# Router phase: normalise, transpose and evacuate loop re-pipelined two chunks deep, with the first two chunks peeled

A Trainium2 kernel in raw Bass, reviewed for correctness before it was run.

## The reference

~~~python
import numpy as np
import jax
import jax.numpy as jnp
def _softmax(x, axis=-1):
    return jax.nn.softmax(x, axis=axis)
def _gelu(x):
    return jax.nn.gelu(x, approximate=True)
def _silu(x):
    return jax.nn.silu(x)
def _sigmoid(x):
    return jax.nn.sigmoid(x)
def _layernorm(x, axis=-1, eps=1e-05):
    m = jnp.mean(x, axis=axis, keepdims=True)
    v = jnp.var(x, axis=axis, keepdims=True)
    return (x - m) / jnp.sqrt(v + eps)
def _scatter_add(tgt, idx, src, axis=0):
    return tgt.at[idx].add(src)
def _segment_sum(src, seg, n):
    return jax.ops.segment_sum(src, seg, n)
kernel_name = 'mk_xattn_ffn_d2_seqx_r8_610894'
def setup_inputs(seed: int=0):
    np.random.seed(seed)
    _w = jnp.asarray
    def _rec_inputs():
        import jax
        import jax.numpy as jnp
        _rk = jax.random.key(seed)
        x = 7.22e-05 + 1 * jax.random.normal(jax.random.fold_in(_rk, 1), (32, 128, 128), jnp.float32)
        _lenS = 128 - jax.random.randint(jax.random.fold_in(_rk, 7), (32,), 0, max(1, 128 // 4) + 1, jnp.int32)
        _lenS2 = 128 - jax.random.randint(jax.random.fold_in(_rk, 8), (32,), 0, max(1, 128 // 4) + 1, jnp.int32)
        _ctx_1024P = jax.random.normal(jax.random.fold_in(_rk, 11), (32, 16, 128), jnp.float32)
        _ctx_1024c = jax.random.dirichlet(jax.random.fold_in(_rk, 511), 0.3 * jnp.ones((16,), jnp.float32), (32, 128))
        _ctx_1024t = jnp.einsum('bsk,bkd->bsd', _ctx_1024c, _ctx_1024P)
        _ctx_1024t = _ctx_1024t * jax.lax.rsqrt(jnp.mean(jnp.square(_ctx_1024t)) + 1e-12) * 0.953939
        ctx_1024 = 4.13588e-05 + 0.999923 * (_ctx_1024t + 0.3 * jax.random.normal(jax.random.fold_in(_rk, 611), (32, 128, 128), jnp.float32))
        return (x, ctx_1024)
    x, ctx_1024 = _rec_inputs()
    def _L0_xattn_setup():
        import jax, jax.numpy as jnp
        import numpy as np
        import math
        EMB = 128
        HEADS = 16
        HEAD_DIM = EMB // HEADS
        key = jax.random.key(seed)
        ks = jax.random.split(key, 11)
        B, S = (4, 256)
        s = 1.0 / math.sqrt(EMB)
        return {'query': jax.random.normal(ks[0], (B, S, EMB), jnp.float32), 'key': jax.random.normal(ks[1], (B, S, EMB), jnp.float32), 'value': jax.random.normal(ks[2], (B, S, EMB), jnp.float32), 'Wq': jax.random.normal(ks[3], (EMB, EMB), jnp.float32) * s, 'bq': jax.random.normal(ks[4], (EMB,), jnp.float32) * s, 'Wk': jax.random.normal(ks[5], (EMB, EMB), jnp.float32) * s, 'bk': jax.random.normal(ks[6], (EMB,), jnp.float32) * s, 'Wv': jax.random.normal(ks[7], (EMB, EMB), jnp.float32) * s, 'bv': jax.random.normal(ks[8], (EMB,), jnp.float32) * s, 'Wo': jax.random.normal(ks[9], (EMB, EMB), jnp.float32) * s, 'bo': jax.random.normal(ks[10], (EMB,), jnp.float32) * s}
    _L0_xattn_all = _L0_xattn_setup()
    _L0_xattn_in = {k: v for k, v in _L0_xattn_all.items() if k in ('Wq', 'bq', 'Wk', 'bk', 'Wv', 'bv', 'Wo', 'bo')}
    del _L0_xattn_all
    def _L0_ffn_setup():
        import jax, jax.numpy as jnp
        import numpy as np
        from jax import lax
        B, S, D = (4, 256, 128)
        E = 8
        K = 2
        F = 408
        NORM_TOPK = True
        key = jax.random.key(seed)
        ks = jax.random.split(key, 8)
        sd = 0.02
        return {'x': jax.random.normal(ks[0], (B, S, D), jnp.float32), 'gate_w': jax.random.normal(ks[1], (E, D), jnp.float32) * sd, 'gate_b': jnp.zeros((E,), jnp.float32), 'up_w': jax.random.normal(ks[2], (E, F, D), jnp.float32) * sd, 'up_b': jnp.zeros((E, F), jnp.float32), 'gp_w': jax.random.normal(ks[3], (E, F, D), jnp.float32) * sd, 'gp_b': jnp.zeros((E, F), jnp.float32), 'down_w': jax.random.normal(ks[4], (E, D, F), jnp.float32) * sd, 'down_b': jnp.zeros((E, D), jnp.float32)}
    _L0_ffn_all = _L0_ffn_setup()
    _L0_ffn_in = {k: v for k, v in _L0_ffn_all.items() if k in ('gate_w', 'gate_b', 'up_w', 'up_b', 'gp_w', 'gp_b', 'down_w', 'down_b')}
    del _L0_ffn_all
    def _L1_xattn_setup():
        import jax, jax.numpy as jnp
        import numpy as np
        D_MODEL = 128
        N_HEADS = 16
        D_KEYS = D_MODEL // N_HEADS
        key = jax.random.key(seed)
        ks = jax.random.split(key, 11)
        B, L, S = (2, 256, 256)
        inp = {'queries': jax.random.normal(ks[0], (B, L, D_MODEL), dtype=jnp.float32), 'keys': jax.random.normal(ks[1], (B, S, D_MODEL), dtype=jnp.float32), 'values': jax.random.normal(ks[2], (B, S, D_MODEL), dtype=jnp.float32), 'Wq': jax.random.normal(ks[3], (D_MODEL, D_MODEL), dtype=jnp.float32) / np.sqrt(D_MODEL), 'bq': jax.random.normal(ks[4], (D_MODEL,), dtype=jnp.float32) / np.sqrt(D_MODEL), 'Wk': jax.random.normal(ks[5], (D_MODEL, D_MODEL), dtype=jnp.float32) / np.sqrt(D_MODEL), 'bk': jax.random.normal(ks[6], (D_MODEL,), dtype=jnp.float32) / np.sqrt(D_MODEL), 'Wv': jax.random.normal(ks[7], (D_MODEL, D_MODEL), dtype=jnp.float32) / np.sqrt(D_MODEL), 'bv': jax.random.normal(ks[8], (D_MODEL,), dtype=jnp.float32) / np.sqrt(D_MODEL), 'Wo': jax.random.normal(ks[9], (D_MODEL, D_MODEL), dtype=jnp.float32) / np.sqrt(D_MODEL), 'bo': jax.random.normal(ks[10], (D_MODEL,), dtype=jnp.float32) / np.sqrt(D_MODEL)}
        return inp
    _L1_xattn_all = _L1_xattn_setup()
    _L1_xattn_in = {k: v for k, v in _L1_xattn_all.items() if k in ('Wq', 'bq', 'Wk', 'bk', 'Wv', 'bv', 'Wo', 'bo')}
    del _L1_xattn_all
    def _L1_ffn_setup():
        import jax, jax.numpy as jnp
        import numpy as np
        TOP_K = 2
        key = jax.random.key(seed)
        k0, k1, k2, k3, k4 = jax.random.split(key, 5)
        B, S, H, I, E = (1, 512, 128, 256, 8)
        hidden_states = jax.random.normal(k0, (B, S, H), dtype=jnp.float32)
        wg = jax.random.normal(k1, (E, H), dtype=jnp.float32) * 0.02
        w1 = jax.random.normal(k2, (E, I, H), dtype=jnp.float32) * 0.02
        w3 = jax.random.normal(k3, (E, I, H), dtype=jnp.float32) * 0.02
        w2 = jax.random.normal(k4, (E, H, I), dtype=jnp.float32) * 0.02
        return {'hidden_states': hidden_states, 'wg': wg, 'w1': w1, 'w3': w3, 'w2': w2}
    _L1_ffn_all = _L1_ffn_setup()
    _L1_ffn_in = {k: v for k, v in _L1_ffn_all.items() if k in ('wg', 'w1', 'w3', 'w2')}
    del _L1_ffn_all
    return {'x': x, 'ctx_1024': ctx_1024, 'L0_xattn_Wq': _L0_xattn_in['Wq'], 'L0_xattn_bq': _L0_xattn_in['bq'], 'L0_xattn_Wk': _L0_xattn_in['Wk'], 'L0_xattn_bk': _L0_xattn_in['bk'], 'L0_xattn_Wv': _L0_xattn_in['Wv'], 'L0_xattn_bv': _L0_xattn_in['bv'], 'L0_xattn_Wo': _L0_xattn_in['Wo'], 'L0_xattn_bo': _L0_xattn_in['bo'], 'L0_ffn_gate_w': _L0_ffn_in['gate_w'], 'L0_ffn_gate_b': _L0_ffn_in['gate_b'], 'L0_ffn_up_w': _L0_ffn_in['up_w'], 'L0_ffn_up_b': _L0_ffn_in['up_b'], 'L0_ffn_gp_w': _L0_ffn_in['gp_w'], 'L0_ffn_gp_b': _L0_ffn_in['gp_b'], 'L0_ffn_down_w': _L0_ffn_in['down_w'], 'L0_ffn_down_b': _L0_ffn_in['down_b'], 'L1_xattn_Wq': _L1_xattn_in['Wq'], 'L1_xattn_bq': _L1_xattn_in['bq'], 'L1_xattn_Wk': _L1_xattn_in['Wk'], 'L1_xattn_bk': _L1_xattn_in['bk'], 'L1_xattn_Wv': _L1_xattn_in['Wv'], 'L1_xattn_bv': _L1_xattn_in['bv'], 'L1_xattn_Wo': _L1_xattn_in['Wo'], 'L1_xattn_bo': _L1_xattn_in['bo'], 'L1_ffn_wg': _L1_ffn_in['wg'], 'L1_ffn_w1': _L1_ffn_in['w1'], 'L1_ffn_w3': _L1_ffn_in['w3'], 'L1_ffn_w2': _L1_ffn_in['w2']}
def reference(x, ctx_1024, L0_xattn_Wq, L0_xattn_bq, L0_xattn_Wk, L0_xattn_bk, L0_xattn_Wv, L0_xattn_bv, L0_xattn_Wo, L0_xattn_bo, L0_ffn_gate_w, L0_ffn_gate_b, L0_ffn_up_w, L0_ffn_up_b, L0_ffn_gp_w, L0_ffn_gp_b, L0_ffn_down_w, L0_ffn_down_b, L1_xattn_Wq, L1_xattn_bq, L1_xattn_Wk, L1_xattn_bk, L1_xattn_Wv, L1_xattn_bv, L1_xattn_Wo, L1_xattn_bo, L1_ffn_wg, L1_ffn_w1, L1_ffn_w3, L1_ffn_w2):
    import jax
    import jax.numpy as jnp
    def _L0_xattn_ref(query, key, value, Wq, bq, Wk, bk, Wv, bv, Wo, bo):
        import jax, jax.numpy as jnp
        import numpy as np
        import math
        EMB = 128
        HEADS = 16
        HEAD_DIM = EMB // HEADS
        B, S, _ = query.shape
        q = query @ Wq.T + bq
        k = key @ Wk.T + bk
        v = value @ Wv.T + bv
        q = q.reshape(B, S, HEADS, HEAD_DIM).transpose(0, 2, 1, 3)
        k = k.reshape(B, S, HEADS, HEAD_DIM).transpose(0, 2, 1, 3)
        v = v.reshape(B, S, HEADS, HEAD_DIM).transpose(0, 2, 1, 3)
        scale = 1.0 / math.sqrt(EMB)
        scores = jnp.einsum('bhqd,bhkd->bhqk', q, k) * scale
        probs = jax.nn.softmax(scores, axis=-1)
        out = jnp.einsum('bhqk,bhkd->bhqd', probs, v)
        out = out.transpose(0, 2, 1, 3).reshape(B, S, EMB)
        return out @ Wo.T + bo
    def _L0_ffn_ref(x, gate_w, gate_b, up_w, up_b, gp_w, gp_b, down_w, down_b):
        import jax, jax.numpy as jnp
        import numpy as np
        from jax import lax
        B, S, D = (4, 256, 128)
        E = 8
        K = 2
        F = 408
        NORM_TOPK = True
        bs, slen, dim = x.shape
        xf = x.reshape(-1, dim)
        N = xf.shape[0]
        scores = jax.nn.softmax(xf @ gate_w.T + gate_b, axis=-1)
        top_w, top_idx = lax.top_k(scores, K)
        if NORM_TOPK:
            top_w = top_w / (top_w.sum(-1, keepdims=True) + 1e-20)
        comb = jnp.zeros((N, E), xf.dtype).at[jnp.arange(N)[:, None], top_idx].add(top_w)
        def step(acc, p):
            uw, ub, gw, gb, dw, db, w = p
            h = jax.nn.silu((xf @ gw.T + gb) * (xf @ uw.T + ub))
            return (acc + w[:, None] * (h @ dw.T + db), None)
        y0 = jnp.zeros_like(xf)
        y, _ = lax.scan(step, y0, (up_w, up_b, gp_w, gp_b, down_w, down_b, comb.T))
        return y.reshape(bs, slen, dim)
    def _L1_xattn_ref(queries, keys, values, Wq, bq, Wk, bk, Wv, bv, Wo, bo):
        import jax, jax.numpy as jnp
        import numpy as np
        D_MODEL = 128
        N_HEADS = 16
        D_KEYS = D_MODEL // N_HEADS
        B, L, _ = queries.shape
        S = keys.shape[1]
        H, E = (N_HEADS, D_KEYS)
        scale = E ** (-0.5)
        q = (queries @ Wq.T + bq).reshape(B, L, H, E)
        k = (keys @ Wk.T + bk).reshape(B, S, H, E)
        v = (values @ Wv.T + bv).reshape(B, S, H, E)
        scores = jnp.einsum('blhe,bshe->bhls', q, k)
        attn = jax.nn.softmax(scores * scale, axis=-1)
        out = jnp.einsum('bhls,bshe->blhe', attn, v).reshape(B, L, H * E)
        return out @ Wo.T + bo
    def _L1_ffn_ref(hidden_states, wg, w1, w3, w2):
        import jax, jax.numpy as jnp
        import numpy as np
        TOP_K = 2
        orig_shape = hidden_states.shape
        H = orig_shape[-1]
        E = wg.shape[0]
        x = hidden_states.reshape(-1, H)
        router_logits = x @ wg.T
        probs = jax.nn.softmax(router_logits, axis=-1)
        topk_w, topk_idx = jax.lax.top_k(probs, TOP_K)
        topk_w = topk_w / jnp.sum(topk_w, axis=-1, keepdims=True)
        expert_w = jnp.sum(jax.nn.one_hot(topk_idx, E, dtype=x.dtype) * topk_w[..., None], axis=1)
        h1 = jnp.einsum('th,eih->tei', x, w1)
        h3 = jnp.einsum('th,eih->tei', x, w3)
        y = jnp.einsum('tei,ehi->teh', jax.nn.silu(h1) * h3, w2)
        out = jnp.einsum('te,teh->th', expert_w, y)
        return out.reshape(orig_shape)
    x = x + _L0_xattn_ref(_layernorm(x, axis=-1), ctx_1024, ctx_1024, L0_xattn_Wq, L0_xattn_bq, L0_xattn_Wk, L0_xattn_bk, L0_xattn_Wv, L0_xattn_bv, L0_xattn_Wo, L0_xattn_bo)
    x = x + _L0_ffn_ref(_layernorm(x, axis=-1), L0_ffn_gate_w, L0_ffn_gate_b, L0_ffn_up_w, L0_ffn_up_b, L0_ffn_gp_w, L0_ffn_gp_b, L0_ffn_down_w, L0_ffn_down_b)
    x = x + _L1_xattn_ref(_layernorm(x, axis=-1), ctx_1024, ctx_1024, L1_xattn_Wq, L1_xattn_bq, L1_xattn_Wk, L1_xattn_bk, L1_xattn_Wv, L1_xattn_bv, L1_xattn_Wo, L1_xattn_bo)
    x = x + _L1_ffn_ref(_layernorm(x, axis=-1), L1_ffn_wg, L1_ffn_w1, L1_ffn_w3, L1_ffn_w2)
    return x
_drawn_inputs = setup_inputs
def setup_inputs(seed=0):
    import zlib
    import numpy as np
    out = dict(_drawn_inputs(seed))
    spreads = {'L0_ffn_gate_b': (0.0, 0.1),
     'L0_ffn_up_b': (0.0, 0.8),
     'L0_ffn_gp_b': (0.0, 0.8),
     'L0_ffn_down_b': (0.0, 0.1)}
    factors = {'L0_xattn_bq': 8.0,
     'L0_xattn_bk': 8.0,
     'L0_ffn_up_w': 8.0,
     'L0_ffn_gp_w': 8.0,
     'L0_ffn_down_w': 8.0,
     'L1_xattn_bq': 3.901,
     'L1_xattn_bk': 8.0,
     'L1_ffn_wg': 8.0,
     'L1_ffn_w1': 8.0,
     'L1_ffn_w3': 8.0,
     'L1_ffn_w2': 8.0}
    for name, (base, spread) in spreads.items():
        noise = np.random.default_rng([zlib.crc32(name.encode()), seed]).standard_normal(out[name].shape)
        drawn = base * np.exp(spread * noise) if base else spread * noise
        out[name] = jnp.asarray(drawn.astype(out[name].dtype))
    for name, factor in factors.items():
        out[name] = (out[name] * factor).astype(out[name].dtype)
    return out
~~~

## The kernel before

This version passed the check below.

Parts that the change does not touch are left out, as marked.

~~~python
from contextlib import ExitStack
import concourse.bass as bass
from concourse import mybir
F32 = mybir.dt.float32
ALU = mybir.AluOpType
ACT = mybir.ActivationFunctionType
AX_X = mybir.AxisListType.X
P = 128
D = 128
HEADS = 16
HD = D // HEADS
QUADS = 4
GROUPS = HEADS // QUADS
SLOT = 32
EXPERTS = 8
EPS = 1e-5
def need(engine, semaphore, count):
    if not isinstance(count, int) or count > 0:
        engine.wait_ge(semaphore, count)
def build_program(nc, t):
    B = t["x"].shape[0]
    NCH = B // 4
    CH = 4 * P
    with ExitStack() as ctx:
        def sb(name, shape):
            return ctx.enter_context(nc.sbuf_tensor(name, shape, F32))
        banks = [ctx.enter_context(nc.psum_tensor(f"bank{i}", [P, 512], F32)) for i in range(8)]
        X = sb("X", [P, B, D])
        XT = sb("XT", [D, B, P])
# ... lines 30 to 34 left out
        QB = sb("QB", [P, 2, GROUPS, QUADS, P])
        KB = sb("KB", [P, 2, GROUPS, QUADS, P])
        def load_constants():
            with ExitStack() as sems:
                loaded = sems.enter_context(nc.semaphore("loaded_const"))
                zeroed = sems.enter_context(nc.semaphore("ident_zeroed"))
                with nc.Block() as block:
# ... lines 42 to 46 left out
                    def _(pool):
                        nc.gpsimd.memset(QB[:], 0.0)
                        nc.gpsimd.memset(KB[:], 0.0)
                        nc.gpsimd.memset(minus_half[:], -0.5)
                        nc.gpsimd.memset(ident[:], 0.0).then_inc(zeroed, 1)
                        pool.wait_ge(zeroed, 1)
                        nc.gpsimd.affine_select(out=ident[:], in_=ident[:], compare_op=ALU.not_equal, fill=1.0,
                                                base=0, pattern=[[-1, P]], channel_multiplier=1)
        def layer_norm_stats(tag):
            with ExitStack() as inner:
                stats = inner.enter_context(nc.sbuf_tensor(f"stats_{tag}", [P, B, 6], F32))
                half = inner.enter_context(nc.sbuf_tensor(f"half_{tag}", [P, 3, B], F32))
                stats_done = inner.enter_context(nc.semaphore(f"stats_done_{tag}"))
                aggr_done = inner.enter_context(nc.semaphore(f"aggr_done_{tag}"))
                eps_done = inner.enter_context(nc.semaphore(f"eps_done_{tag}"))
                with nc.Block() as block:
                    @block.vector
                    def _(dve):
                        with dve.Fori(0, B) as b:
                            nc.vector.bn_stats(stats[:, b, :], X[:, b, :]).then_inc(stats_done, 1)
                        dve.wait_ge(stats_done, B)
                        V = nc.vector
                        mean_e, mean_o, sq_e, sq_o = (stats[:, :, k] for k in (1, 4, 2, 5))
                        V.tensor_tensor(half[:, 0, :], mean_e, mean_o, ALU.add).then_inc(aggr_done, 1)
                        V.tensor_tensor(half[:, 1, :], mean_e, mean_o, ALU.subtract).then_inc(aggr_done, 1)
                        V.tensor_tensor(half[:, 2, :], sq_e, sq_o, ALU.add).then_inc(aggr_done, 1)
                        dve.wait_ge(aggr_done, 3)
                        V.tensor_scalar(mean[:], half[:, 0, :], 0.5, None, ALU.mult).then_inc(aggr_done, 1)
                        V.scalar_tensor_tensor(half[:, 1, :], half[:, 1, :], 0.25, half[:, 1, :], ALU.mult,
                                               ALU.mult).then_inc(aggr_done, 1)
                        dve.wait_ge(aggr_done, 5)
                        V.scalar_tensor_tensor(rstd[:], half[:, 2, :], 1.0 / D, half[:, 1, :], ALU.mult,
# ... lines 79 to 86 left out
        def attention(layer):
            tag = f"L{layer}"
            scale = (1.0 / D ** 0.5) if layer == 0 else HD ** -0.5
            with ExitStack() as inner:
                def isb(name, shape):
                    return inner.enter_context(nc.sbuf_tensor(f"{name}_{tag}", shape, F32))
                def sem(name):
                    return inner.enter_context(nc.semaphore(f"{name}_{tag}"))
# ... lines 95 to 102 left out
                C = isb("C", [P, 2, D])
                XN = isb("XN", [P, 2, D])
                XB = isb("XB", [P, 2, D])
                XCT = isb("XCT", [D, 2, 2, P])
                QS = isb("QS", [P, 2, GROUPS, P])
                QA = isb("QA", [P, 2, GROUPS, P])
                KS = isb("KS", [P, 2, GROUPS, P])
                VA = isb("VA", [P, 2, HEADS, SLOT])
                NM = isb("NM", [P, 2, GROUPS, P])
                MX = isb("MX", [P, 2, HEADS])
                E = isb("E", [P, GROUPS, QUADS, P])
                OS = isb("OS", [P, 2, GROUPS, P])
                RD = isb("RD", [P, 2, HEADS])
                ON = isb("ON", [P, 2, D])
                ONT = isb("ONT", [D, 2, P])
# ... lines 118 to 133 left out
                out_done, x_done = sem("out_done"), sem("x_done")
                def pipeline(engine, step):
                    for n in range(-1, 4):
                        step(n, n % 2, n <= B - 2, n >= 0, n >= 1, n >= 2)
# ... lines 138 to 144 left out
                with nc.Block() as block:
                    @block.sync
                    def _(sp):
# ... lines 148 to 164 left out
                        def step_and_context(n, p, front, mid, back, tail):
                            step(n, p, front, mid, back, tail)
                            if not isinstance(n, int) or 0 <= n + 3 < B and n >= -1:
                                sp.wait_ge(t_done, n + 2)
                                sp.dma_start(C[:, 1 - p, :], context(n + 3)).then_inc(ctx_in[1 - p], 16)
                        def context(n):
# ... lines 171 to 191 left out
                    def _(pe):
                        pe.wait_ge(params_in, 8 * 16)
                        pe.wait_ge(fill_done, 3)
                        def weigh(m, q, g):
# ... lines 196 to 198 left out
                            for i in range(QUADS):
                                mm = nc.tensor.matmul(bank_o[SLOT * i:SLOT * i + SLOT, P * g:P * g + P],
                                                      VA[:, q, QUADS * g + i, :], E[:, g, i, :],
                                                      start=True, stop=True)
                            if g == GROUPS - 1:
                                mm.then_inc(pv_done, 1)
                        def step(n, p, front, mid, back, tail):
                            q = 1 - p
                            if mid:
                                pe.wait_ge(q_ready, n + 1)
                                pe.wait_ge(kb_in[p], 4 * loads(n, p))
                                for g in range(GROUPS):
                                    need(pe, max_done, 4 * n + g - 1)
                                    nc.tensor.matmul(bank_s[g % 2][:], QS[:, p, g, :], KB[:, p, g, :, :],
                                                     start=True, stop=True).then_inc(s_done, 1)
                            if front:
                                pe.wait_ge(xn_ready, n + 2)
                                pe.wait_ge(ctx_in[q], loads(n + 1, q))
                                need(pe, x_done, n - 2)
                                nc.tensor.transpose(bank_t[:, 0:P], XN[:, q, :], ident[:])
                                nc.tensor.transpose(bank_t[:, P:2 * P], C[:, q, :], ident[:]).then_inc(t_done, 1)
                            if tail:
                                pe.wait_ge(os_ready, n - 1)
                                need(pe, k_ready, n + 1) if mid else None
                                for g in range(GROUPS):
                                    mm = nc.tensor.transpose(bank_k[:, P * g:P * g + P], OS[:, p, g, :], ident[:])
                                mm.then_inc(ot_done, 1)
                            if mid:
                                pe.wait_ge(nm_ready, n + 1)
                                for g in range(GROUPS):
                                    mm = nc.tensor.matmul(bank_q[:, P * g:P * g + P], NM[:, p, g, :], ident[:],
                                                          start=True, stop=True)
                                mm.then_inc(mt_done, 1)
                            if back:
                                pe.wait_ge(v_ready, n)
                                pe.wait_ge(qb_in[q], 4 * loads(n - 1, q))
                                for g in range(GROUPS):
                                    need(pe, exp_done, 4 * (n - 1) + g - 1)
                                    nc.tensor.matmul(bank_st[g % 2][:], KS[:, q, g, :], QB[:, q, g, :, :],
                                                     start=True, stop=True).then_inc(st_done, 1)
                                    if g >= 1:
                                        weigh(n - 1, q, g - 1)
                                weigh(n - 1, q, GROUPS - 1)
                            if tail:
                                pe.wait_ge(on_ready, n - 1)
                                if front:
                                    pe.wait_ge(xct_ready, n + 2)
                                nc.tensor.transpose(bank_t[:, 0:P], ON[:, p, :], ident[:]).then_inc(ont_done, 1)
                            if front:
                                pe.wait_ge(xct_ready, n + 2)
                                for g in range(GROUPS):
                                    mm = nc.tensor.matmul(bank_k[:, P * g:P * g + P], wk[:, g, :], XCT[:, q, 1, :],
                                                          start=True, stop=True)
                                mm.then_inc(k_done, 1)
                                if tail:
                                    pe.wait_ge(ont_ready, n - 1)
                                nc.tensor.matmul(bank_t[:, 0:P], XCT[:, q, 1, :], wv[:],
                                                 start=True, stop=True).then_inc(v_done, 1)
                                if mid:
                                    pe.wait_ge(qa_ready, n + 1)
                                for g in range(GROUPS):
                                    mm = nc.tensor.matmul(bank_q[:, P * g:P * g + P], wq[:, g, :], XCT[:, q, 0, :],
                                                          start=True, stop=True)
                                mm.then_inc(q_done, 1)
                            if tail:
                                pe.wait_ge(ont_ready, n - 1)
                                if front:
                                    pe.wait_ge(v_ready, n + 2)
                                nc.tensor.matmul(bank_t[:, 0:P], ONT[:, p, :], wo[:],
                                                 start=True, stop=True).then_inc(out_done, 1)
                        pipeline(pe, step)
                    @block.scalar
                    def _(act):
                        def step(n, p, front, mid, back, tail):
                            q = 1 - p
                            if front:
                                act.wait_ge(t_done, n + 2)
                                need(act, q_done, n)
                                nc.scalar.activation(XCT[:, q, :, :], bank_t[:, 0:2 * P].rearrange("p (a b) -> p a b", a=2),
                                                     ACT.Copy).then_inc(xct_ready, 1)
                            if back:
                                for g in range(GROUPS):
                                    act.wait_ge(st_done, 4 * (n - 1) + g + 1)
                                    if g == 0:
                                        need(act, pv_done, n - 1)
                                    nc.scalar.activation(E[:, g, :, :], bank_st[g % 2][:].rearrange("p (i k) -> p i k", i=QUADS),
                                                         ACT.Exp, scale=scale).then_inc(exp_done, 1)
                                act.wait_ge(pv_done, n)
                                need(act, ot_done, n - 2)
                                nc.scalar.activation(OS[:, q, :, :], bank_o[:].rearrange("p (g k) -> p g k", g=GROUPS),
                                                     ACT.Copy).then_inc(os_ready, 1)
                            if tail:
                                act.wait_ge(ont_done, n - 1)
                                need(act, out_done, n - 3)
                                nc.scalar.activation(ONT[:, p, :], bank_t[:, 0:P], ACT.Copy).then_inc(ont_ready, 1)
                        pipeline(act, step)
                    @block.vector
                    def _(dve):
                        dve.wait_ge(params_in, 8 * 16)
                        dve.wait_ge(fill_done, 3)
                        def step(n, p, front, mid, back, tail):
                            q = 1 - p
                            if front:
                                need(dve, t_done, n)
                                nc.vector.tensor_scalar(XN[:, q, :], X[:, n + 1, :], mean[:, bass.ds(n + 1, 1)],
                                                        rstd[:, bass.ds(n + 1, 1)], ALU.subtract,
                                                        ALU.mult).then_inc(xn_ready, 1)
                            if mid:
                                for g in range(GROUPS):
                                    dve.wait_ge(s_done, 4 * n + g + 1)
                                    nc.vector.tensor_reduce(MX[:, p, QUADS * g:QUADS * g + QUADS],
                                                            bank_s[g % 2][:].rearrange("p (i k) -> p i k", i=QUADS),
                                                            AX_X, ALU.max).then_inc(max_done, 1)
                                dve.wait_ge(max_done, 4 * n + 4)
                                need(dve, mt_done, n - 1)
                                nc.vector.tensor_scalar(NM[:, p, :, HD:P:SLOT],
                                                        MX[:, p, :].rearrange("p (g i) -> p g i", g=GROUPS),
                                                        -1.0, None, ALU.mult).then_inc(nm_ready, 1)
                            if tail:
                                dve.wait_ge(ot_done, n - 1)
                                outs = bank_k[:].rearrange("p (h c) -> p h c", c=SLOT)
                                nc.vector.reciprocal(RD[:, p, :].rearrange("p (h o) -> p h o", o=1),
                                                     outs[:, :, HD:HD + 1]).then_inc(rd_ready, 1)
                                dve.wait_ge(rd_ready, n - 1)
                                need(dve, ont_done, n - 3)
                                nc.vector.tensor_tensor(ON[:, p, :].rearrange("p (h d) -> p h d", h=HEADS),
                                                        outs[:, :, 0:HD],
                                                        RD[:, p, :].unsqueeze(2).to_broadcast([P, HEADS, HD]),
                                                        ALU.mult).then_inc(on_ready, 1)
                            if mid:
                                dve.wait_ge(mt_done, n + 1)
                                if not isinstance(n, int) or n >= 2:
                                    dve.wait_ge(qb_in[p], 4 * loads(n - 2, p))
                                nc.vector.tensor_tensor(QA[:, p, :, :], bank_q[:].rearrange("p (g k) -> p g k", g=GROUPS),
                                                        QS[:, p, :, :], ALU.add).then_inc(qa_ready, 1)
                            if front:
                                dve.wait_ge(k_done, n + 2)
                                need(dve, pv_done, n)
                                if back:
                                    dve.wait_ge(kb_in[q], 4 * loads(n - 1, q))
                                nc.vector.tensor_tensor(KS[:, q, :, :], bank_k[:].rearrange("p (g k) -> p g k", g=GROUPS),
                                                        bk[:].unsqueeze(2).to_broadcast([P, GROUPS, P]),
                                                        ALU.add).then_inc(k_ready, 1)
                                dve.wait_ge(v_done, n + 2)
                                nc.vector.tensor_tensor(VA[:, q, :, 0:HD], bank_t[:, 0:P].rearrange("p (h d) -> p h d", h=HEADS),
                                                        bv[:].rearrange("p (h d) -> p h d", h=HEADS),
                                                        ALU.add).then_inc(v_ready, 1)
                                dve.wait_ge(q_done, n + 2)
                                need(dve, s_done, 4 * n)
                                need(dve, qa_ready, n)
                                nc.vector.tensor_tensor(QS[:, q, :, :], bank_q[:].rearrange("p (g k) -> p g k", g=GROUPS),
                                                        bq[:].unsqueeze(2).to_broadcast([P, GROUPS, P]),
                                                        ALU.add).then_inc(q_ready, 1)
                            if tail:
                                dve.wait_ge(out_done, n - 1)
                                dve.wait_ge(xb_ready, n - 1)
                                nc.vector.tensor_tensor(X[:, n - 2, :], bank_t[:, 0:P], XB[:, p, :],
                                                        ALU.add).then_inc(x_done, 1)
                        pipeline(dve, step)
        def route(layer):
            tag = f"R{layer}"
            with ExitStack() as inner:
                def isb(name, shape):
                    return inner.enter_context(nc.sbuf_tensor(f"{name}_{tag}", shape, F32))
                def sem(name):
                    return inner.enter_context(nc.semaphore(f"{name}_{tag}"))
                gate = isb("gate", [D, EXPERTS])
                gate_b = isb("gate_b", [P, EXPERTS])
                XN = isb("XN", [P, 2, 4, D])
                LG = isb("LG", [P, B, EXPERTS])
                PR = isb("PR", [P, B, EXPERTS])
                T1 = isb("T1", [P, B, EXPERTS])
                T2 = isb("T2", [P, B, EXPERTS])
                T3 = isb("T3", [P, B, EXPERTS])
                R1 = isb("R1", [P, B])
                V1 = isb("V1", [P, B])
                V2 = isb("V2", [P, B])
                KEEP = isb("KEEP", [P, B, EXPERTS])
                bank_t, bank_l = banks[0:2], banks[2]
                params_in = sem("params_in")
                xn_ready, t_done, xt_ready = sem("xn_ready"), sem("t_done"), sem("xt_ready")
                lg_done, chain, exp_in, exp_out = sem("lg_done"), sem("chain"), sem("exp_in"), sem("exp_out")
                keep_ready = sem("keep_ready")
                with nc.Block() as block:
                    @block.sync
                    def _(sp):
                        sp.dma_start(gate[:], t[f"L{layer}_gateT"]).then_inc(params_in, 16)
                        sp.dma_start(gate_b[:], t["L0_gateB"]).then_inc(params_in, 16)
                    @block.gpsimd
                    def _(pool):
                        nc.gpsimd.memset(KEEP[:, :, 1:EXPERTS], 1.0)
                        nc.gpsimd.memset(KEEP[:, :, 0:1], 0.0).then_inc(keep_ready, 1)
                    @block.tensor
                    def _(pe):
                        pe.wait_ge(params_in, 32)
                        with pe.Fori(0, NCH // 2) as j:
                            for u in range(2):
                                pe.wait_ge(xn_ready, (2 * j + u) * 4 + 4)
                                for k in range(4):
                                    mm = nc.tensor.transpose(bank_t[u][:, P * k:P * k + P], XN[:, u, k, :], ident[:])
                                mm.then_inc(t_done, 1)
                                pe.wait_ge(xt_ready, 2 * j + u + 1)
                        for b in range(B):
                            mm = nc.tensor.matmul(bank_l[:, EXPERTS * b:EXPERTS * b + EXPERTS], XT[:, b, :], gate[:],
                                                  start=True, stop=True)
                        mm.then_inc(lg_done, 1)
                    @block.scalar
                    def _(act):
                        with act.Fori(0, NCH // 2) as j:
                            for u in range(2):
                                c = 2 * j + u
                                act.wait_ge(t_done, c + 1)
                                act.nop()
                                nc.scalar.activation(XT[:, bass.ds(4 * c, 4), :], bank_t[u][:].rearrange("p (k c) -> p k c", k=4),
                                                     ACT.Copy).then_inc(xt_ready, 1)
                        act.wait_ge(exp_in, 1)
                        nc.scalar.activation(PR[:], LG[:], ACT.Exp).then_inc(exp_out, 1)
                    @block.vector
                    def _(dve):
                        with dve.Fori(0, NCH // 2) as j:
                            for u in range(2):
                                c = 2 * j + u
                                for k in range(4):
                                    if k == 0:
                                        dve.wait_ge(t_done, c)
                                    nc.vector.tensor_scalar(XN[:, u, k, :], X[:, 4 * c + k, :],
                                                            mean[:, bass.ds(4 * c + k, 1)],
                                                            rstd[:, bass.ds(4 * c + k, 1)], ALU.subtract,
                                                            ALU.mult).then_inc(xn_ready, 1)
                        count = [0]
                        def then(ins):
                            count[0] += 1
                            ins.then_inc(chain, 1)
                            dve.wait_ge(chain, count[0])
                        V = nc.vector
                        def wide(a):
                            return a[:].unsqueeze(2).to_broadcast([P, B, EXPERTS])
                        dve.wait_ge(params_in, 32)
                        dve.wait_ge(keep_ready, 1)
                        dve.wait_ge(lg_done, 1)
                        logits = bank_l[:, 0:B * EXPERTS].rearrange("p (b e) -> p b e", e=EXPERTS)
                        if layer == 0:
                            then(V.tensor_tensor(T1[:], logits, gate_b[:].unsqueeze(1).to_broadcast([P, B, EXPERTS]), ALU.add))
                        else:
                            then(V.tensor_copy(T1[:], logits))
                        then(V.tensor_reduce(R1[:], T1[:], AX_X, ALU.max))
                        V.tensor_tensor(LG[:], T1[:], wide(R1), ALU.subtract).then_inc(exp_in, 1)
                        dve.wait_ge(exp_out, 1)
                        then(V.tensor_reduce(R1[:], PR[:], AX_X, ALU.add))
                        then(V.reciprocal(V1[:], R1[:]))
                        then(V.tensor_tensor(T1[:], PR[:], wide(V1), ALU.mult))
                        then(V.tensor_reduce(V1[:], T1[:], AX_X, ALU.max))
                        then(V.tensor_tensor(T2[:], T1[:], wide(V1), ALU.is_equal))
                        then(V.tensor_tensor_scan(T3[:].rearrange("p b e -> p (b e)"), KEEP[:].rearrange("p b e -> p (b e)"),
                                                  T2[:].rearrange("p b e -> p (b e)"), 0.0, ALU.mult, ALU.add))
                        then(V.scalar_tensor_tensor(T2[:], T3[:], 1.0, T2[:], ALU.is_equal, ALU.mult))
                        then(V.scalar_tensor_tensor(PR[:], T2[:], -2.0, T1[:], ALU.mult, ALU.add))
                        then(V.tensor_reduce(V2[:], PR[:], AX_X, ALU.max))
                        then(V.tensor_tensor(LG[:], PR[:], wide(V2), ALU.is_equal))
                        then(V.tensor_tensor_scan(T3[:].rearrange("p b e -> p (b e)"), KEEP[:].rearrange("p b e -> p (b e)"),
                                                  LG[:].rearrange("p b e -> p (b e)"), 0.0, ALU.mult, ALU.add))
                        then(V.scalar_tensor_tensor(LG[:], T3[:], 1.0, LG[:], ALU.is_equal, ALU.mult))
                        then(V.tensor_tensor(T2[:], T2[:], LG[:], ALU.add))
                        then(V.tensor_tensor(V1[:], V1[:], V2[:], ALU.add))
                        if layer == 0:
                            then(V.tensor_scalar(V1[:], V1[:], 1e-20, None, ALU.add))
                        then(V.reciprocal(V2[:], V1[:]))
                        then(V.tensor_tensor(T1[:], T1[:], T2[:], ALU.mult))
                        then(V.tensor_tensor(comb[:], T1[:], wide(V2), ALU.mult))
        def experts(layer):
            tag = f"F{layer}"
            tiles, F = (4, 102) if layer == 0 else (2, 128)
            KD = F + 1 if layer == 0 else F
            with ExitStack() as inner:
                def isb(name, shape):
                    return inner.enter_context(nc.sbuf_tensor(f"{name}_{tag}", shape, F32))
                def sem(name):
                    return inner.enter_context(nc.semaphore(f"{name}_{tag}"))
# ... lines 477 to 481 left out
                GS = isb("GS", [P, 2, CH])
                HP = isb("HP", [P, 2, CH])
                H = isb("H", [P, 2, tiles, CH])
# ... lines 485 to 491 left out
                NT = EXPERTS * tiles
                n_params = 5 if layer == 0 else 3
                with nc.Block() as block:
# ... lines 495 to 503 left out
                    def _(pool):
                        nc.gpsimd.memset(H[:], 1.0).then_inc(ones_done, 1)
                    @block.tensor
                    def _(pe):
                        pe.wait_ge(params_in, 16 * n_params)
                        pe.wait_ge(ones_done, 1)
                        def down(c, e, base):
# ... lines 511 to 515 left out
                            for k in range(4):
                                for j in range(tiles):
                                    K = KD if j == 0 else F
                                    mm = nc.tensor.matmul(bank_y[e % 2][:, P * k:P * k + P],
                                                          H[0:K, e % 2, j, P * k:P * k + P], dw[0:K, e, j, :],
                                                          start=(j == 0), stop=(j == tiles - 1))
                            mm.then_inc(y_done, 1)
                        def chunk(c, base):
                            xs = XT[:, bass.ds(4 * c, 4), :]
                            for e in range(EXPERTS):
                                for j in range(tiles):
                                    m = e * tiles + j
                                    first = isinstance(base, int) and base == 0
                                    if m >= 2 or not first:
                                        pe.wait_ge(gs_ready, base * NT + m - 1)
                                    nc.tensor.matmul(bank_g[m % 2][0:F, :], gw[:, e, j, :], xs,
                                                     start=True, stop=True).then_inc(g_done, 1)
                                    if m >= 2 or not first:
                                        pe.wait_ge(hp_ready, base * NT + m - 1)
                                    nc.tensor.matmul(bank_u[m % 2][0:F, :], uw[:, e, j, :], xs,
                                                     start=True, stop=True).then_inc(u_done, 1)
                                if e >= 1:
                                    down(c, e - 1, base)
                            down(c, EXPERTS - 1, base)
                        chunk(0, 0)
                        with pe.Fori(1, NCH) as c:
                            chunk(c, c)
                    @block.scalar
                    def _(act):
                        if layer == 0:
                            act.wait_ge(params_in, 16 * n_params)
                        act.wait_ge(ones_done, 1)
                        def chunk(c, base):
                            first = isinstance(base, int) and base == 0
                            for m in range(NT + 1):
                                if m < NT:
                                    act.wait_ge(g_done, base * NT + m + 1)
                                    if m >= 2 or not first:
                                        act.wait_ge(hp_ready, base * NT + m - 1)
                                    if layer == 0:
                                        nc.scalar.activation(GS[0:F, m % 2, :], bank_g[m % 2][0:F, :], ACT.Identity,
# ... lines 557 to 560 left out
                                if layer == 0 and m >= 1:
                                    k = m - 1
                                    e, j = k // tiles, k % tiles
                                    act.wait_ge(hp_ready, base * NT + k + 1)
                                    if j == 0 and (e >= 2 or not first):
                                        act.wait_ge(y_done, base * EXPERTS + e - 1)
                                    nc.scalar.activation(H[0:F, e % 2, j, :], HP[0:F, k % 2, :],
                                                         ACT.Silu).then_inc(h_ready, 1)
                        chunk(0, 0)
                        with act.Fori(1, NCH) as c:
                            chunk(c, c)
                    @block.vector
                    def _(dve):
                        if layer == 0:
                            dve.wait_ge(params_in, 16 * n_params)
                        dve.wait_ge(ones_done, 1)
                        def update(c, e, base):
                            dve.wait_ge(y_done, base * EXPERTS + e + 1)
                            for k in range(4):
                                if k == 0 and not (isinstance(base, int) and base == 0 and e == 0):
                                    dve.wait_ge(x_done, base * EXPERTS + e)
                                ins = nc.vector.scalar_tensor_tensor(
                                    X[:, 4 * c + k, :], bank_y[e % 2][:, P * k:P * k + P],
                                    comb[:, 4 * c + k, e:e + 1], X[:, 4 * c + k, :], ALU.mult, ALU.add)
                            ins.then_inc(x_done, 1)
                        def chunk(c, base):
                            first = isinstance(base, int) and base == 0
                            for m in range(NT):
# ... lines 589 to 591 left out
                                if layer == 0:
                                    if m >= 2 or not first:
                                        dve.wait_ge(h_ready, base * NT + m - 1)
                                    nc.vector.scalar_tensor_tensor(HP[0:F, m % 2, :], bank_u[m % 2][0:F, :],
                                                                   ub[:, m:m + 1], GS[0:F, m % 2, :], ALU.add,
                                                                   ALU.mult).then_inc(hp_ready, 1)
                                else:
                                    if j == 0 and (e >= 2 or not first):
                                        dve.wait_ge(y_done, base * EXPERTS + e - 1)
                                    nc.vector.tensor_tensor(H[0:F, e % 2, j, :], bank_u[m % 2][0:F, :],
                                                            GS[0:F, m % 2, :], ALU.mult).then_inc(hp_ready, 1)
                                if e >= 1 and j == tiles - 1:
                                    update(c, e - 1, base)
                            update(c, EXPERTS - 1, base)
                        chunk(0, 0)
                        with dve.Fori(1, NCH) as c:
                            chunk(c, c)
        def store():
            with ExitStack() as sems:
                stored = sems.enter_context(nc.semaphore("stored"))
# ... lines 612 to 624 left out
def _layouts(inputs):
# ... lines 626 to 651 left out
    for n, g, u, dn, tiles in ((0, "L0_ffn_gp_w", "L0_ffn_up_w", "L0_ffn_down_w", 4),
                               (1, "L1_ffn_w1", "L1_ffn_w3", "L1_ffn_w2", 2)):
        F = a[g].shape[1] // tiles
# ... lines 655 to 666 left out
def kernel(**inputs):
# ... lines 668 to 673 left out
    for name, a in _layouts(inputs).items():
        arrays[f"in_{name}"] = a
        tensors[name] = nc.dram_tensor(f"in_{name}", a.shape, _mybir.dt.from_np(a.dtype), kind="ExternalInput").ap()
    shape = inputs["x"].shape
    tensors["out"] = nc.dram_tensor("out_x", shape, F32, kind="ExternalOutput").ap()
# ... lines 679 to 682 left out
~~~

## The change

The router's first loop normalises four batch rows per chunk on the Vector engine, transposes them on the Tensor engine and copies them to `XT` on the Scalar engine. Previously the Tensor engine stopped after each chunk until the Scalar engine had emptied the bank, so the two halves of `XN` and the two banks of `bank_t` gave little overlap. The change lets each engine run ahead until it would reuse a buffer from two chunks earlier. A shared `chunks` helper unrolls chunks 0 and 1, where no reuse wait is needed, and loops over the rest.

~~~diff
--- before.py
+++ after.py
@@ -378,8 +378,14 @@
                 params_in = sem("params_in")
                 xn_ready, t_done, xt_ready = sem("xn_ready"), sem("t_done"), sem("xt_ready")
                 lg_done, chain, exp_in, exp_out = sem("lg_done"), sem("chain"), sem("exp_in"), sem("exp_out")
                 keep_ready = sem("keep_ready")
+                def chunks(engine, chunk):
+                    for c in range(2):
+                        chunk(c, c)
+                    with engine.Fori(0, (NCH - 2) // 2) as j:
+                        for u in range(2):
+                            chunk(2 * j + 2 + u, u)
                 with nc.Block() as block:
                     @block.sync
                     def _(sp):
                         sp.dma_start(gate[:], t[f"L{layer}_gateT"]).then_inc(params_in, 16)
@@ -390,42 +396,39 @@
                         nc.gpsimd.memset(KEEP[:, :, 0:1], 0.0).then_inc(keep_ready, 1)
                     @block.tensor
                     def _(pe):
                         pe.wait_ge(params_in, 32)
-                        with pe.Fori(0, NCH // 2) as j:
-                            for u in range(2):
-                                pe.wait_ge(xn_ready, (2 * j + u) * 4 + 4)
-                                for k in range(4):
-                                    mm = nc.tensor.transpose(bank_t[u][:, P * k:P * k + P], XN[:, u, k, :], ident[:])
-                                mm.then_inc(t_done, 1)
-                                pe.wait_ge(xt_ready, 2 * j + u + 1)
+                        def chunk(c, u):
+                            pe.wait_ge(xn_ready, 4 * c + 4)
+                            need(pe, xt_ready, c - 1)
+                            for k in range(4):
+                                mm = nc.tensor.transpose(bank_t[u][:, P * k:P * k + P], XN[:, u, k, :], ident[:])
+                            mm.then_inc(t_done, 1)
+                        chunks(pe, chunk)
+                        pe.wait_ge(xt_ready, NCH)
                         for b in range(B):
                             mm = nc.tensor.matmul(bank_l[:, EXPERTS * b:EXPERTS * b + EXPERTS], XT[:, b, :], gate[:],
                                                   start=True, stop=True)
                         mm.then_inc(lg_done, 1)
                     @block.scalar
                     def _(act):
-                        with act.Fori(0, NCH // 2) as j:
-                            for u in range(2):
-                                c = 2 * j + u
-                                act.wait_ge(t_done, c + 1)
-                                act.nop()
-                                nc.scalar.activation(XT[:, bass.ds(4 * c, 4), :], bank_t[u][:].rearrange("p (k c) -> p k c", k=4),
-                                                     ACT.Copy).then_inc(xt_ready, 1)
+                        def chunk(c, u):
+                            act.wait_ge(t_done, c + 1)
+                            nc.scalar.activation(XT[:, bass.ds(4 * c, 4), :], bank_t[u][:].rearrange("p (k c) -> p k c", k=4),
+                                                 ACT.Copy).then_inc(xt_ready, 1)
+                        chunks(act, chunk)
                         act.wait_ge(exp_in, 1)
                         nc.scalar.activation(PR[:], LG[:], ACT.Exp).then_inc(exp_out, 1)
                     @block.vector
                     def _(dve):
-                        with dve.Fori(0, NCH // 2) as j:
-                            for u in range(2):
-                                c = 2 * j + u
-                                for k in range(4):
-                                    if k == 0:
-                                        dve.wait_ge(t_done, c)
-                                    nc.vector.tensor_scalar(XN[:, u, k, :], X[:, 4 * c + k, :],
-                                                            mean[:, bass.ds(4 * c + k, 1)],
-                                                            rstd[:, bass.ds(4 * c + k, 1)], ALU.subtract,
-                                                            ALU.mult).then_inc(xn_ready, 1)
+                        def chunk(c, u):
+                            need(dve, t_done, c - 1)
+                            for k in range(4):
+                                nc.vector.tensor_scalar(XN[:, u, k, :], X[:, 4 * c + k, :],
+                                                        mean[:, bass.ds(4 * c + k, 1)],
+                                                        rstd[:, bass.ds(4 * c + k, 1)], ALU.subtract,
+                                                        ALU.mult).then_inc(xn_ready, 1)
+                        chunks(dve, chunk)
                         count = [0]
                         def then(ins):
                             count[0] += 1
                             ins.then_inc(chain, 1)
~~~

## The check

The check is the build for the chip, then a run in the instruction-level simulator with its race detector on. The run must end, and the outputs must be finite and agree with the reference within bounds. The ways it can end:

A. it passes
B. a data race: two accesses to the same memory (SBUF, PSUM or DRAM) that nothing orders, a PSUM bank conflict among them
C. a semaphore race: a wait that different increments can meet, or an increment or clear that is not ordered with a wait and can change what the wait sees
D. deadlock or hang: instructions wait on each other for ever, whether the build finds the cycle, the simulator stops, or the run times out
E. NaN or inf turns up in an output or on the way
F. wrong values: finite, but they differ from the reference by more than the check allows
G. a read of memory that was never written or still holds another tile's data, or an access out of bounds
H. the build refuses the kernel: no space, an operand or instruction that the hardware rules do not allow, or a check of the builder such as low-precision accumulation
I. the chip stops the program with an error

## The review, before the run

The shapes give B = 32 and NCH = 8. `chunks` runs c = 0 and 1 in Python, then `engine.Fori(0, (NCH - 2) // 2)`, which is three trips of two. With `2 * j + 2 + u` those trips cover c = 2 to 7. Eight chunks run on each engine, and c always has the parity of u, so the buffer index matches the chunk.

**`bank_t[u]` in PSUM.** The Tensor engine writes it and the Scalar engine reads it.
- Read after write: the last transpose increments `t_done`, and the reader waits with `act.wait_ge(t_done, c + 1)`. The three earlier transposes finish before it because matmuls complete in program order.
- Reuse: chunk c overwrites the bank of chunk c-2. `need(pe, xt_ready, c - 1)` requires c-1 evacuations, which are chunks 0 to c-2. For c = 2 it waits for 1, and for c = 7 it waits for 6.
- This is the weaker replacement for the old full stop, and it is exactly strong enough.
- While the Scalar engine reads one bank, the Tensor engine can only be writing the other. Each is a separate `[P, 512]` fp32 tensor, one full 2 KiB bank, so no bank is shared.

**`XN[:, u]`.** The Vector engine writes it and the Tensor engine reads it.
- Data: `pe.wait_ge(xn_ready, 4 * c + 4)` matches four increments per chunk, ending at 32.
- Reuse: `need(dve, t_done, c - 1)` means chunks 0 to c-2 have been transposed. The old wait at `c` was one chunk stricter than two buffers require.
- The wait precedes k = 0, so it covers all four writes.

**`XT`.** Each chunk writes its own four rows, so nothing is reused inside the loop. The gate matmuls read all 32 rows. The old in-loop wait on `xt_ready` protected them. The new `pe.wait_ge(xt_ready, NCH)` replaces it, and eight increments meet it.

**Semaphore ownership.** `xn_ready` is raised only by the Vector engine, `t_done` only by the Tensor engine and `xt_ready` only by the Scalar engine. Running ahead therefore cannot let an increment from another engine satisfy a wait. Waits are thresholds, so a value already past the target is harmless.

**Peeled waits.** For c = 0 and 1 the counts are -1 and 0, and `need` skips both. In the loop the count is a register expression, so `need` always waits, and the smallest value is 1.

**Deadlock.** Tensor chunk c depends on Vector chunk c and Scalar chunk c-2. Vector chunk c depends on Tensor chunk c-2, and Scalar chunk c on Tensor chunk c. Every dependence points to the same or an earlier chunk, and there is no cycle within one chunk.

**Indices with a Python integer.** `bass.ds(4 * c, 4)` and `X[:, 4 * c + k, :]` now also receive integers. The attention phase already uses `bass.ds(n + 1, 1)` and `X[:, n + 1, :]` with integer n, and `experts` slices `XT` with c = 0.

**Registers.** The loop needs about as many expressions per engine as before: `4c+4` and `c-1` on the Tensor engine, `c+1` and `4c` on the Scalar engine.

**Numerics and uninitialised reads.** The operations and operands are unchanged, and every byte read has been written by the chunk being waited on. Bank 2 is written only after all of `XT` is ready.

**Least trusted place.** The removed `act.nop()` stood between a register-valued wait and an ACTIVATE whose output address is held in a register. It is the only such instruction on the Scalar engine in the shown code, so the nop might have hidden a build or simulator restriction. The Vector engine already pairs a register-valued wait directly with dynamic operands in attention (`need(dve, t_done, n)` before `X[:, n + 1, :]`), and the Tensor engine does so in `experts`. The nop also supplies no ordering: `t_done` comes from the transpose itself. The PSUM page of the Trainium skill says a nop runs on the sequencer and does not signal engine completion.

Chances: A 90%, B 3%, C 1%, D 2%, E 0.5%, F 1%, G 0.5%, H 1.5%, I 0.5%.

Forecast: A.

## The result

The version passed the check.

## Which parts matter

Each of these was run through the same check:

- the change without its part at lines 394 to 400 (from `with pe.Fori(0, NCH // 2) as j:`) of the kernel before: passed the check
- the change without its part at lines 407 to 413 (from `with act.Fori(0, NCH // 2) as j:`) of the kernel before: passed the check
- the change without its part at lines 418 to 427 (from `with dve.Fori(0, NCH // 2) as j:`) of the kernel before: passed the check

## Why

The change holds because each new reuse wait still reaches the chunk that last used the buffer being reused, and a final wait covers the gate matmuls. The counts are small enough to work through. B is 32 and NCH is 8, so `chunks` peels c = 0 and 1, and `engine.Fori(0, (NCH - 2) // 2)` makes three trips of two, c = 2 to 7. Over the phase the Vector engine raises `xn_ready` to 32, the Tensor engine raises `t_done` to 8 and the Scalar engine raises `xt_ready` to 8.

**The transpose banks.** `need(pe, xt_ready, c - 1)` stands before the four transposes into `bank_t[u]`. For c = 2 it needs one evacuation, that of chunk 0, the previous user of bank 0. For c = 7 it needs six, chunks 0 to 5, and chunk 5 was the previous user of bank 1. A count of `c - 2` would let chunk 2 write bank 0 with no evacuation required, while the Scalar engine could still be reading it (not run).

**The other direction.** `act.wait_ge(t_done, c + 1)` holds the copy until chunk c's fourth transpose has completed. One increment covers all four because matmuls complete in program order, as the TensorE page of the Trainium skill states. The same increment says that the four reads of `XN[:, u]` are over.

**The normalised rows.** `need(dve, t_done, c - 1)` releases `XN[:, u]` once chunk c-2 has been transposed. Each chunk raises `xn_ready` four times, so `pe.wait_ge(xn_ready, 4 * c + 4)` needs all four writes of chunk c. A target one lower would leave the k = 3 row unprotected (not run).

**The gate matmuls.** The old loop waited for each evacuation, so `XT` was complete when it ended. In the new loop the Tensor engine's last wait, at c = 7, asks for only six evacuations, which are rows 0 to 23. The added `pe.wait_ge(xt_ready, NCH)` covers rows 24 to 31. Without it the gate matmuls would read the rows of chunks 6 and 7 with nothing ordering them after the Scalar engine's writes (not run).

**The start.** For c = 0 and 1 the reuse counts are -1 and 0. `need` emits no wait for an integer that is not positive, and peeling makes these counts integers. Inside the loop the smallest count is 1.

**Progress.** Tensor chunk c needs Vector chunk c and Scalar chunk c-2. Vector chunk c needs Tensor chunk c-2, and Scalar chunk c needs Tensor chunk c. No chain of these returns to its own start.

**The left-out parts.** Three further versions each kept the old loop on one engine, and all three passed. They fit the reading that the engines meet through the increments per chunk, which the change leaves at four, one and one. Each old loop has a stricter or equal wait, and here it fitted beside two new ones. With the old Tensor loop, the full stop per chunk returns. With the old Vector loop, `dve.wait_ge(t_done, c)` asks for one more chunk than necessary and can still be met. With the old Scalar loop, `act.nop()` returns, so the check passes both with and without it.

**What the evidence does not settle.** No run used a weaker wait, so the exact margin rests on the counting above. No timing is shown, so whether the overlap saves time is open. Why the nop was there is also open. The helper needs an even NCH, as the old loop did; only NCH = 8 was run.

## On a chip

The pass does not show chip timing or behaviour, and the new overlap has the Tensor engine writing one transpose bank while the Scalar engine may be reading the other. The PSUM page of the Trainium skill reports such pairs on different banks as running clean, and the code's waits keep the two engines off the same bank. Whether removing `act.nop()` matters on a chip rests on nothing shown.

## The review in hindsight

The forecast was right. The deciding step was working the reuse count through: "For c = 2 it waits for 1, and for c = 7 it waits for 6", together with noticing that `pe.wait_ge(xt_ready, NCH)` takes over a duty that the old in-loop wait performed for the gate matmuls.

The place it trusted least, the removed `act.nop()`, proved harmless in this check: the full change passes without the nop, and the version with the old Scalar loop passes with it. The review closed that doubt by analogy with the Vector and Tensor engines, which was reasonable but gave no direct case on the Scalar engine.

One step was thin. "The loop needs about as many expressions per engine as before" lists the Tensor and Scalar engines and leaves out the Vector engine, which has the most register-valued indices (`4 * c + k` in three operands for each k). The old Vector loop used index expressions of the same form, which would have supported the point. The review also did not say how many `XT` rows the loop itself leaves unprotected; that is eight, rows 24 to 31.

## What to carry to other kernels

When a full stop per trip is relaxed into a reuse wait, work out the required count for the first looped trip and the last trip, and match it to the trip that last used the same buffer. Then list everything the old stop also protected, above all readers after the loop, and check that one final wait covers the trips still in flight. If the increments per trip stay the same on every engine, check whether each engine's old waits can still be met beside the others' new loops; if so, the change can be run with one engine's old loop kept, as the three left-out runs did here.
